# A change to a kernel

A Trainium2 kernel in raw Bass. Each change is traced through the code before it is run; then its result is given, and at the end why.

## The inputs

From the reference program:

~~~python
kernel_name = 'mk_gnn_preln_d4_gnn_r32_7f8534'
~~~

The reference program's inputs, by name, type and shape:

~~~text
x: float32 [3125, 256]
src: int32 [50000]
dst: int32 [50000]
edge_weight: float32 [50000]
L0_gnn_eps: float32 [1]
L0_gnn_W1: float32 [256, 256]
L0_gnn_b1: float32 [256]
L0_gnn_g1: float32 [256]
L0_gnn_be1: float32 [256]
L0_gnn_W2: float32 [256, 256]
L0_gnn_b2: float32 [256]
L0_gnn_g2: float32 [256]
L0_gnn_be2: float32 [256]
L1_gnn_W1: float32 [256, 256]
L1_gnn_b1: float32 [256]
L1_gnn_W2: float32 [512, 256]
L1_gnn_b2: float32 [256]
L1_gnn_Wl: float32 [512, 256]
L1_gnn_bl: float32 [256]
L1_gnn_root_idx: int32 [128]
L2_gnn_W: float32 [256, 256]
L2_gnn_b: float32 [256]
L3_gnn_W1: float32 [256, 1024]
L3_gnn_att_src1: float32 [4, 256]
L3_gnn_att_dst1: float32 [4, 256]
L3_gnn_b1: float32 [1024]
L3_gnn_gn_w: float32 [1024]
L3_gnn_gn_b: float32 [1024]
L3_gnn_gn_ms: float32 [1024]
L3_gnn_W2: float32 [1024, 256]
L3_gnn_att_src2: float32 [1, 256]
L3_gnn_att_dst2: float32 [1, 256]
L3_gnn_b2: float32 [256]
~~~

## The kernel

This version passes the check below. Parts that the changes do not touch are left out, as marked.

~~~python
from contextlib import ExitStack
import concourse.bass as bass
from concourse import mybir
ALU = mybir.AluOpType
ACT = mybir.ActivationFunctionType
F32 = mybir.dt.float32
BF16 = mybir.dt.bfloat16
I32 = mybir.dt.int32
U32 = mybir.dt.uint32
U16 = mybir.dt.uint16
AX_X = mybir.AxisListType.X
N = 3125
Q = 125
NB = N // Q
# ... lines 15 to 32 left out
HALF = [(0, 13), (13, 12)]
COLS = [nj * Q for j0, nj in HALF]
# ... lines 35 to 40 left out
PB = NB // PARTS
# ... lines 42 to 44 left out
def slots_of(units):
    slot, width, count, prior = [], [], [], []
    at, user, uses = 0, {}, [0] * 4
    for i, (g, part) in enumerate(units):
        w = 2 if PG[g][1] > 2 else 1
        at += at % w
        first = at % 4
# ... lines 52 to 59 left out
        at = (at + w) % 4
# ... lines 61 to 65 left out
STEPS = 2 * HEADS
LCR = 6
HCR = 6
TR = 4
# ... lines 70 to 75 left out
class Chain:
# ... lines 77 to 80 left out
    def mark(self, ins):
        self.n += 1
        ins.then_inc(self.sem, 1)
    def join(self, but=0):
# ... lines 85 to 88 left out
    def loop(self, trips, per):
        with self.eng.Fori(0, trips) as iv:
            n0 = self.n
# ... lines 92 to 96 left out
def gnn_stack(nc, x, src, dst, edge_weight, eps0, W01, b01, g01, be01, W02, b02, g02, be02,
              W11, b11, W12, b12, Wl1, bl1, root_idx, W2, b2, W31, as31, ad31, b31, gnw, gnb, gnms,
              W32, as32, ad32, b32, out):
    with ExitStack() as ctx:
        sems = {}
        def S(name):
            if name not in sems:
                sems[name] = ctx.enter_context(nc.semaphore(name))
            return sems[name]
# ... lines 106 to 111 left out
        WCH = [(h0 * Q + o, w) for h, (h0, nh) in enumerate(HALF) for o, w in CHUNKS[h]]
# ... lines 113 to 121 left out
        R = sb("R", [128, 4 * N])
        PT = sb("PT", [128, 4 * 4 * Q])
# ... lines 124 to 127 left out
        LW = COLS[0]
# ... lines 129 to 133 left out
        CSTF = [PT[:, 0:2 * PW], B[:, 0:2 * PW]]
# ... lines 135 to 144 left out
        tmp = [PT[:, s * 2 * D:(s + 1) * 2 * D] for s in range(2)]
        pjunk = PT[:, 4 * D:4 * D + 4 * Q]
        LC = [R[:, TR * LW + s * HW:TR * LW + (s + 1) * HW].bitcast(U16) for s in range(LCR)]
        TT = [R[:, s * LW:(s + 1) * LW] for s in range(TR)]
# ... lines 149 to 162 left out
        denB = wB[:, CT * NYC * 6:CT * NYC * 6 + COLS[1]]
        den_of = [PT[:, 0:LW] for k in range(STEPS - 2)] + [Xf[:, 2 * LW:3 * LW], denB, PT[:, 0:LW], denB]
# ... lines 165 to 170 left out
        ident = sb("ident", [128, 128])
        ones = sb("ones", [128, 128])
# ... lines 173 to 194 left out
        dcol = sb("dcol", [128, HALF[0][1]])
# ... lines 196 to 206 left out
        landed = PT[:, 800:800 + NMG]
# ... lines 208 to 224 left out
        bminf = PT[:, 900:900 + NMG]
        tnum = PT[:, 1000:1000 + NMG]
        rsel = PT[:, 0:len(PG) * NMG].rearrange("p (g t) -> p g t", g=len(PG))
# ... lines 228 to 240 left out
        ps = ctx.enter_context(nc.psum_tensor("ps", [128, 8, 512], F32))
        block = ctx.enter_context(nc.Block())
        NCH = [(n0, min(4 * Q, N - n0)) for n0 in range(0, N, 4 * Q)]
        JP = [(j, min(2, NB - j)) for j in range(0, NB, 2)]
        CB = [(j, min(4, NB - j)) for j in range(0, NB, 4)]
        NE = HALF[0][1]
# ... lines 247 to 249 left out
        EARLY = [(j, half) for j in range(NE) for half in range(2)]
        LATE = [(j, half) for half in range(2) for j in range(NE, NB)]
        ES = 3
        HE = [len(EARLY[i::ES]) if i < ES else 0 for i in range(HCR)]
        EB = [t.bitcast(U16) for t in (Fb[:, 2 * LW:2 * LW + HW], wB[:, 0:HW], R[:, TR * LW + LCR * HW:TR * LW + (LCR + 1) * HW])]
        macc0 = [PT[:, 0:LW], wA[:, 0:COLS[1]]]
        FE = wA[:, COLS[1]:COLS[1] + KT * 4 * Q].rearrange("p (k n) -> p k n", k=KT)
        EARLY_S = {13: 0, 15: 1, 17: 2, 18: 3}
        EARLY_MAX = {}
        for j in range(14, NB):
            n0 = sum(len(v) for v in EARLY_MAX.values())
            EARLY_MAX[j] = range(n0, n0 + 1)
        BESIDE = sum(len(v) for v in EARLY_MAX.values())
        XAT = {LCR + 7 + 2 * i: (i * 5 * D, (i + 1) * 5 * D) for i in range(NB // 5)}
        GT = (STEPS - 2) // 2 * KT
        WS = 3
        WSLOT = [(c % WS) * CT * 4 * Q for c in range(len(WCH))]
        WBLK = [n0 // Q for n0, nn in WCH] + [NB]
        NL0, NTR = 4 * len(PUNITS), PB * len(PUNITS)
        def items(k):
            layer, h = divmod(k, 2)
            if layer:
# ... lines 272 to 284 left out
        for k in range(LAYERS):
            at = 1 if k + 1 < 4 else 2
            for it in items(k):
                AUX.append((it, k))
                PLAN[k + 1][min(at, NB - 1)].append(len(AUX) - 1)
                at += 1
            if k == 1:
                AUX.append(("rootr2", None))
                PLAN[2][at].append(len(AUX) - 1)
# ... lines 294 to 323 left out
        HT = PT[:, :].rearrange("p (s k n) -> p s k n", s=2, k=KT)
# ... lines 325 to 337 left out
                return 1 + len(PAIRS_OF[half])
            return 1 + 3 * len(CHUNKS[half]) + (len(MGROUPS[half]) + 1 if k < STEPS - 2 else 0)
        PRE = [len(MGROUPS[0]) + 1, len(MGROUPS[1]) + 1]
        aux0 = [sum(PRE) + sum(results(i) for i in range(k)) for k in range(STEPS)]
        pre2 = aux0[-1] + results(STEPS - 1)
        aux0 += [pre2 + sum(PRE), pre2 + sum(PRE) + results(STEPS)]
        YN = STEPS // 2 * KT * NYC
        def yn(k, c, co):
            return (k // 2) * KT * NYC + (k % 2) * KT * len(CHUNKS[0]) + c * KT + co
        DPE = STEPS - 2
        DQ = [(1, 0, 2 * Q), (1, 1, 0)]
        def first_of(p):
            return len(MGROUPS[p % 2]) + 1 if p < STEPS - 2 else 0
        def sum_count(q):
            k, j = divmod(q, NB)
            return (NB // 2 if j % 2 else NB - NB // 2) * k + j // 2
        denQ = PT[:, LW:LW + 3 * Q]
        def den_span(k):
            return (0, 0) if k < DPE else (0, COLS[k % 2])
        def den_adds(q):
            k, j = divmod(q, NB)
            return sum(NB for i in range(k) if den_span(i)[1]) + (j if k < STEPS + 2 and den_span(k)[1] else 0)
        EVS = [7, 6]
        ev0 = [sum(EVS[i % 2] for i in range(k)) for k in range(STEPS + 3)]
        LAND = 4
        PART = [(0, 112), (112, Q)]
        ZREG = 64
        ORDER = [MG - 1, 1, 2, 0]
        LNP = [(0, 0, NB), (1, 0, NB)] + [(l,) + HALF[h] for l in (2, 3) for h in range(2)]
# ... lines 367 to 373 left out
        def _(sp):
# ... lines 375 to 387 left out
            for i in range(NB + ZQ):
                if i >= ZQ:
                    sp.wait_ge(S(f"zeroed{i % ZQ}"), 16 * (i // ZQ))
                    sp.sem_inc(S("zero_ok"), 1)
                if i < NB:
                    sp.dma_start(flat[i], zero).then_inc(S(f"zeroed{i % ZQ}"), 16)
            def pair_load(i):
                g, part = PUNITS[i]
                j0, nb = PG[g]
                if part == 0:
                    windows = sp.value_load(rneed[0:1, g:g + 1], min_val=1, max_val=NMG)
                    sp.wait_ge(S("rounds_done"), windows)
                    sp.sem_inc(S("begun"), 1)
# ... lines 401 to 437 left out
            for q in range(4 * NB):
                k, j = divmod(q, NB)
                c0, w = HALF[k % 2][0] * Q, COLS[k % 2]
# ... lines 441 to 443 left out
            for q in range(4 * NB, 6 * NB):
                k, j = divmod(q, NB)
                c0, w = HALF[k % 2][0] * Q, COLS[k % 2]
# ... lines 447 to 450 left out
            def lc_load(r, j, half):
                sp.dma_start(LC[r % LCR][:, 0:COLS[half]], ct_d[j, :, HALF[half][0] * Q:HALF[half][0] * Q + COLS[half]])\
# ... lines 453 to 467 left out
            def result_out(p, i):
                y0 = first_of(p) + 1 + len(CHUNKS[p % 2])
                if y0 <= i < y0 + 2 * len(CHUNKS[p % 2]):
                    y_store(p, (i - y0) // KT, (i - y0) % KT)
                if p < STEPS - 2 and i == first_of(p) - 1:
# ... lines 473 to 477 left out
            for r in range(LCR, len(LATE)):
                sp.wait_ge(S("l3_max"), len(EARLY) + r - LCR + 1)
# ... lines 480 to 505 left out
            def wide_load(c):
                n0, nn = WCH[c]
# ... lines 508 to 511 left out
            sp.wait_ge(S("l3_den"), den_adds(STEPS * NB))
# ... lines 513 to 542 left out
        def _(pool):
# ... lines 544 to 566 left out
            for k in range(NMG):
                if k % 2 == 0:
                    pool.wait_ge(S("merged"), k // 2 + 1)
                if k < ZREG:
                    blocks = pool.value_load(bneed[0:1, k:k + 1], min_val=1, max_val=NB)
                    pool.wait_ge(S("zero_ok"), blocks)
                    pool.sem_inc(S("begun"), 1)
# ... lines 574 to 582 left out
                elif k:
                    one = pool.value_load(rwait[0:1, 0, k - 1:k], min_val=32, max_val=32 * (NMG // LAND))
                    pool.wait_ge(S(f"first_two{(k - 1) % LAND}"), one)
                    pool.sem_inc(S("begun"), 1)
                    pool.wait_ge(S(f"last_two{(k - 1) % LAND}"), one)
                    pool.sem_inc(S("begun"), 1)
                    two = pool.value_load(rwait[0:1, 1, k - 2:k - 1], min_val=32, max_val=32 * (NMG // LAND))
                    pool.wait_ge(S(f"last_two{(k - 2) % LAND}"), two)
                    pool.sem_inc(S("begun"), 1)
                for n, i in enumerate(ORDER):
                    if n == 2 and k >= 2:
                        last_two(k - 2)
                        pool.sem_inc(S("rounds_done"), 1)
# ... lines 596 to 598 left out
                    pool.indirect_dma_start(pairs, bass.IndirectOffsetOnAxis(ap=key_u[:, c:c + 1], axis=0),
                                            val[:, c, :], None, compute_op=ALU.add)\
                        .then_inc(S(f"{'first' if n < 2 else 'last'}_two{k % LAND}"), 16)
            for k in range(NMG - 2, NMG):
                first_two(k)
                last_two(k)
                pool.sem_inc(S("rounds_done"), 1)
# ... lines 606 to 616 left out
            def den_sum(q):
# ... lines 618 to 623 left out
                if j >= 2:
                    pool.dma_start(den_d[a][k % 2], TT[q % TR][:, 4 * Q:w], accum_op=ALU.add).then_inc(S(f"den_sum{a}"), 16)
# ... lines 626 to 628 left out
                pool.dma_start(den_d[a][k % 2], TT[q % TR][:, 4 * Q:w]).then_inc(S(f"den_sum{a}"), 16)
            def den_back(p, a):
                w = COLS[p % 2]
                pool.wait_ge(S(f"den_sum{a}"), 16 * sum_count((p + 1) * NB + a))
                if a == 0:
                    pool.wait_ge(S("aux_full"), aux0[p - 1] + first_of(p - 1) + 1 if p else sum(PRE))
                    pool.dma_start(PT[:, 4 * Q:w], den_d[0][p % 2]).then_inc(S("den_back"), 16)
                    return
                pool.wait_ge(S("den_back"), 32 * p + 16)
                pool.dma_start(PT[:, 4 * Q:w], den_d[1][p % 2], accum_op=ALU.add).then_inc(S("den_back"), 16)
            pool.wait_ge(S("aux_pe"), NAUX)
            g.memset(R[96:128, 0:TR * LW], 0.0).then_inc(S("rows_clear"), 1)
# ... lines 641 to 654 left out
        def _(pe):
            mm = nc.tensor.matmul
# ... lines 657 to 686 left out
            tr = nc.tensor.transpose
            pe.wait_ge(S("need_raw"), 1)
            tr(ps[0:1, 7, 0:ECC], bmax[0:ECC, 0:1], ident[0:ECC, 0:ECC])
            tr(ps[0:1, 7, ECC:2 * ECC], bmin[0:ECC, 0:1], ident[0:ECC, 0:ECC]).then_inc(S("needT"), 1)
# ... lines 691 to 744 left out
            def l0_chunk(i, c):
# ... lines 746 to 748 left out
                for k in range(KT):
# ... lines 750 to 757 left out
                    for m in own:
                        at = (j0 + m - part * PB) * Q - o
# ... lines 760 to 793 left out
            def aux_item(a):
# ... lines 795 to 797 left out
                if it == "norms":
# ... lines 799 to 801 left out
                    for f in range(CT):
                        last = mm(ps[:, 7, HEADS:HEADS + 1], ones[:, :], vsb[:, f:f + 1], start=f == 0, stop=f == CT - 1,
                                  skip_group_check=True)
# ... lines 805 to 827 left out
                else:
# ... lines 829 to 841 left out
                    for m in range(nb):
                        b = b0 + m
                        for f in range(KT):
                            last = mm(ps[0:Q, 7, m * D:(m + 1) * D], src_[:, f, b * Q:(b + 1) * Q], w[:, f, :],
                                      start=f == 0, stop=f == KT - 1 and layer < 2)
                        if layer == 2:
                            last = mm(ps[0:Q, 7, m * D:(m + 1) * D], cn[h][0:Q, b * Q:(b + 1) * Q], bcs[0:Q, 3, :],
                                      start=False, stop=True)
                last.then_inc(S("aux_pe"), 1)
            def early_scores(g):
# ... lines 852 to 858 left out
                for j in range(j0, j0 + nj):
                    for f in range(KT):
                        last = mm(ps[0:Q, 6, j * 2 * HEADS:(j + 1) * 2 * HEADS], FE[:, f, (j - j0) * Q:(j - j0 + 1) * Q],
                                  va[:, f, :], start=f == 0, stop=f == KT - 1, skip_group_check=True)
                last.then_inc(S("ald_mm"), 1)
            def step_unit(q):
# ... lines 865 to 880 left out
                for f in range(KT):
                    for c, (o, w) in enumerate(CHUNKS[half]):
                        bank, at = bank_of(f, c)
# ... lines 884 to 888 left out
                        last = mm(ps[:, bank, at:at + w], rows[0:Q, j, f * 128:(f + 1) * 128], TL[q % TS][0:Q, o:o + w],
                                  start=j == 0 and at == 0, stop=j == NB - 1, skip_group_check=c == 3)
                last.then_inc(S("l12_pe"), 1)
                if k == 0:
                    if j == 0:
                        pe.wait_ge(S("aux_dve"), 1)
                    for f in range(KT):
                        last = mm(ps[:, 7, f:f + 1], H[0:Q, j, f * 128:(f + 1) * 128], pick[0:Q, j:j + 1],
                                  start=j == 0 and f == 0, stop=j == NB - 1, skip_group_check=True)
# ... lines 898 to 911 left out
            def score_columns(j0, nj):
                for j in range(j0, j0 + nj):
                    for k in range(KT):
                        last = mm(ps[0:Q, 6, j * 2 * HEADS:(j + 1) * 2 * HEADS], F[:, k, j * Q:(j + 1) * Q],
# ... lines 916 to 931 left out
            def aux_bank(a, two, first):
                n = a - 1 if two and not first else a
                if n > 0:
                    pe.wait_ge(S("aux_free"), n)
                return 6 + a % 2 if two else 7
            def max_columns(half, g, bank, acc=macc):
                b0, nb = MGROUPS[half][g]
                for b in range(nb):
                    last = tr(ps[0:Q, bank, b * Q:(b + 1) * Q],
                                               acc[half][0:Q, (b0 + b) * Q:(b0 + b + 1) * Q], ident[0:Q, 0:Q])
                last.then_inc(S("aux_full"), 1)
            def uv_columns(n, half, bank):
                nj = HALF[half][1]
                pe.wait_ge(S("uv_made"), n + 1)
                tr(ps[0:2 * nj, bank, 0:Q], uvc[0:Q, 0:2 * nj], ident[0:Q, 0:Q])\
                    .then_inc(S("aux_full"), 1)
            def prelude_first(a0, sem, n, n0, acc):
# ... lines 949 to 953 left out
                uv_columns(n0, 0, aux_bank(a0 + PRE[0] - 1, True, False))
            def prelude_second(a0, sem, n, n0, acc, i):
# ... lines 956 to 959 left out
                    pe.wait_ge(S(sem), n)
                if i < PRE[1] - 1:
                    max_columns(1, i, bank, acc)
                else:
                    uv_columns(n0 + 1, 1, bank)
            def den_columns(p, bank):
                j0, nj = HALF[p % 2]
                d0, d1 = den_span(p)
                if p < DPE:
                    pe.wait_ge(S("den_back"), 32 * (p + 1))
                    d0, d1 = 4 * Q, COLS[p % 2]
                else:
                    pe.wait_ge(S("l3_den"), den_adds(NB * (p + 1)))
                for b in range(d0 // Q, d1 // Q):
                    last = mm(ps[0:Q, bank, b:b + 1], den_of[p][0:Q, b * Q:(b + 1) * Q], ones[0:Q, 0:1],
                              start=True, stop=True, skip_group_check=True)
                if p < DPE:
                    pe.wait_ge(S("den_out"), p + 1)
                    for i in range(DQ[p % 2][0]):
                        last = tr(ps[0:Q, bank, (i + 1) * 128:(i + 2) * 128], denQ[:, i * Q:(i + 1) * Q], ident[:, :])
                last.then_inc(S("aux_full"), 1)
            def den_row(p, c, bank):
                o, w = CHUNKS[p % 2][c]
                if c == 0:
                    pe.wait_ge(S("den_inverted"), p + 1)
                for b in range(o // Q, (o + w) // Q):
                    last = tr(ps[:, bank, b * Q - o:(b + 1) * Q - o], dcol[0:Q, b:b + 1].to_broadcast([Q, 128]),
                              ident[0:Q, 0:Q])
                last.then_inc(S("aux_full"), 1)
            def project(p, c, co, bank):
# ... lines 990 to 993 left out
                for f in range(KT):
                    last = mm(ps[:, bank, 0:w], w31[:, f, m:m + 128], aggT[0][:, f, o:o + w], start=f == 0, stop=f == KT - 1)
                last.then_inc(S("aux_full"), 1)
            def result(p, i, two=False):
                if not 0 <= i < results(p):
                    return
                g = first_of(p)
                y0 = g + 1 + len(CHUNKS[p % 2])
                bank = aux_bank(aux0[p] + i, two, i == 0)
# ... lines 1003 to 1013 left out
                    project(p, (i - y0) // KT, (i - y0) % KT, bank)
            def unit(q, rows):
                k, j = divmod(q, NB)
                half = k % 2
                pe.wait_ge(S("l3_t"), q + 1)
                for f in range(KT):
                    for c, (o, w) in enumerate(CHUNKS[half]):
                        bank, at = bank_of(f, c)
                        if j == 0 and k not in (0, STEPS) and bank < 6:
                            pe.wait_ge(S("agg_ev"), ev0[k - 1] + bank + 1)
                        if j == 0 and bank == 6 and f == 0 and 0 < k <= DPE:
                            pe.wait_ge(S("den_out"), k)
                        if j == 0 and bank == 6 and f == 0:
                            pe.wait_ge(S("aux_free"), PRE[0] if k == 0 else aux0[k - 1] if k < STEPS else pre2 + PRE[0])
                        last = mm(ps[:, bank, at:at + w], rows[0:Q, j, f * 128:(f + 1) * 128], TT[q % TR][0:Q, o:o + w],
                                  start=j == 0 and at == 0, stop=j == NB - 1, skip_group_check=c == 3)
                if k < DPE:
                    if j == 0 and k:
                        pe.wait_ge(S("den_out"), k)
                    nb, first, at = DQ[half]
                    for c in range(4):
                        last = mm(ps[c * 32:(c + 1) * 32, 6, at:at + nb * Q], ones[0:Q, 0:32],
                                  TT[q % TR][0:Q, c * nb * Q:(c + 1) * nb * Q],
                                  start=j == 0 and first == 1, stop=j == NB - 1, skip_group_check=True)
                last.then_inc(S("l3_pe"), 1)
            prelude_first(0, "l3_max", len(EARLY) + len(LATE) // 2, 0, macc0)
            for q in range(STEPS * NB):
                unit(q, Bn)
                if q < NB:
                    prelude_second(0, "l3_max", 2 * NB, 0, macc0, q - 1)
                else:
                    result(q // NB - 1, q % NB - 2)
            for i in range(results(STEPS - 1)):
                result(STEPS - 1, i, True)
            pe.wait_ge(S("agg_ev"), ev0[STEPS])
            pe.wait_ge(S("va_made"), 1)
            def wide_block(n, slot, b, t0, t1):
                for t in range(t0, t1):
                    last = mm(ps[0:Q, n % 4, 0:D + 2], slot[:, t, b * Q:(b + 1) * Q], w32[:, t, :], start=t == 0, stop=False)
                if t1 == CT:
                    mm(ps[0:Q, n % 4, 0:D], ones[0:1, 0:Q], bcs[0:1, 4, :], start=False, stop=True).then_inc(S("ring_pe"), 1)
            n = 0
            for c, (n0, nn) in enumerate(WCH):
# ... lines 1057 to 1069 left out
            def out_pair(p, n, bank):
# ... lines 1071 to 1073 left out
                for m in range(nb):
                    for f in range(KT):
                        last = tr(ps[0:Q, bank, m * D + f * 128:m * D + (f + 1) * 128],
                                                   aggT[1][:, f, (b0 + m) * Q:(b0 + m + 1) * Q], ident[:, :])
                last.then_inc(S("aux_full"), 1)
            def out_result(p, i, two=False):
                if not 0 <= i < results(p):
                    return
                bank = aux_bank(aux0[p] + i, two, i == 0)
# ... lines 1083 to 1096 left out
        def _(act):
            a = nc.scalar.activation
            act.wait_ge(S("edgeT"), 1)
            a(wgt.rearrange("p (c i) -> p i c", i=EA), ps[0:Q, 5, 0:EC].rearrange("p (i c) -> p i c", i=EA), ACT.Copy)\
# ... lines 1101 to 1114 left out
            for n, (what, g, x_) in enumerate(HW_SEQ):
                j, nj = CB[g]
                act.wait_ge(S("ring_pe"), base["hw"] + n + 1)
                if what == "turn":
                    a(HT[:, g % 2, x_, 0:nj * Q], ps[:, n % 4, 0:nj * Q], ACT.Copy).then_inc(S("ring_ev"), 1)
                else:
                    nb = hw_blocks(g, x_)
                    a(H[0:Q, x_:x_ + nb, :].rearrange("p j f -> p (j f)"), ps[0:Q, n % 4, 0:nb * D], ACT.Copy)\
# ... lines 1123 to 1134 left out
            for i, (g, part) in enumerate(PUNITS):
# ... lines 1136 to 1139 left out
                for b in range(PB):
                    n = PB * i + b
                    act.wait_ge(S("tr_pe"), n + 1)
                    a(wst[0:Q, b, 0:nb * Q], ps[0:Q, 4 + 2 * (n % 2), 0:nb * Q], ACT.Copy)
                    a(cst[0:Q, b, 0:nb * Q], ps[0:Q, 5 + 2 * (n % 2), 0:nb * Q], ACT.Copy).then_inc(S("tr_ev"), 1)
# ... lines 1145 to 1148 left out
            def normalise_features(bn, src_, buf):
# ... lines 1150 to 1152 left out
                for n0, nn in NCH:
                    for c in range(KT):
                        a(buf[:, c, n0:n0 + nn], src_[:, c, n0:n0 + nn], ACT.Relu, scale=aff[:, 2, c:c + 1],
                          bias=aff[:, 3, c:c + 1]).then_inc(S(bn + "_done"), 1)
            def batch_norm(y, bn, buf, bias):
                n = 0
                for n0, nn in NCH:
                    for c in range(KT):
                        act.wait_ge(S("ring_pe"), base[y] + n + 1)
                        a(buf[:, c, n0:n0 + nn], ps[:, n % 4, 0:nn], ACT.Identity, bias=cols[:, bias, c:c + 1])\
# ... lines 1163 to 1171 left out
            def evac_f0(k):
# ... lines 1173 to 1175 left out
                for c, (o, w) in enumerate(CHUNKS[k % 2]):
                    if c < 3:
# ... lines 1178 to 1180 left out
                        else:
                            a(dst, src_, ACT.Copy).then_inc(S("evA"), 1)
# ... lines 1183 to 1186 left out
                    else:
                        a(aggL[:, :, o:o + w], ps[:, 6, 0:KT * Q].rearrange("p (k q) -> p k q", k=KT), ACT.Copy)\
# ... lines 1189 to 1193 left out
            for q in range(4 * NB, 6 * NB):
                n = q - 4 * NB
                k, j = divmod(q, NB)
                w = COLS[k % 2]
# ... lines 1198 to 1201 left out
                a(TL[q % TS][0:Q, 0:w], C16[n % CS][0:Q, 0:w], ACT.Copy).then_inc(S("cast"), 1)
# ... lines 1203 to 1213 left out
            def exp_unit(q):
                k, j = divmod(q, NB)
                w = COLS[k % 2]
                act.wait_ge(S("l3_a"), q + 1)
                t = TT[q % TR][0:Q, 0:w]
                s2 = asc[0:Q, 2, (k // 2) * NB + j:(k // 2) * NB + j + 1] if k < STEPS else asb[0:Q, 2, j:j + 1]
                a(t, t, ACT.Exp, bias=s2).then_inc(S("l3_exp"), 1)
            def evac_step(k, dst):
# ... lines 1222 to 1224 left out
                if 1 <= k < STEPS:
                    act.wait_ge(S("aux_full"), aux0[k - 1] + first_of(k - 1) + 1 + 3 * len(CHUNKS[(k - 1) % 2]))
                if k == STEPS + 1:
                    act.wait_ge(S("aux_full"), aux0[k])
                for f in range(KT):
                    for c, (o, w) in enumerate(CHUNKS[k % 2][0:3]):
                        a(dst[:, f, o:o + w], ps[:, bank_of(f, c)[0], 0:w], ACT.Copy).then_inc(S("agg_ev"), 1)
                if k % 2 == 0:
                    a(dst[:, :, 12 * Q:13 * Q], ps[:, 6, 0:KT * Q].rearrange("p (k q) -> p k q", k=KT), ACT.Copy)\
                        .then_inc(S("agg_ev"), 1)
                if k < DPE:
                    nb, first, at = DQ[k % 2]
                    a(denQ[:, 0:nb * Q], ps[:, 6, at:at + nb * Q], ACT.Copy).then_inc(S("den_out"), 1)
            for q in range(STEPS * NB):
                exp_unit(q)
                if q >= NB and q % NB == 2:
                    evac_step(q // NB - 1, aggT[0])
            act.wait_ge(S("gn_var"), 1)
            a(aff[:, 1, 0:GT], aff[:, 0, 0:GT], ACT.Sqrt).then_inc(S("gn_std"), 1)
            evac_step(STEPS - 1, aggT[0])
            act.wait_ge(S("gn_aff"), 1)
            def wide_normalise(c, n0, nn):
                act.wait_ge(S(f"wide_in{c % WS}"), 16 * (c // WS + 1))
# ... lines 1248 to 1255 left out
            def wide_evac(n):
                act.wait_ge(S("ring_pe"), base["z3"] + n + 1)
                a(H[0:Q, n, :], ps[0:Q, n % 4, 0:D], ACT.Copy)
                a(asb[0:Q, 0, n:n + 1], ps[0:Q, n % 4, D:D + 1], ACT.Identity, scale=kb[0:Q, 0, HEADS:HEADS + 1],
                  bias=small[0:Q, 1:2])
                a(ald[0:Q, n, 0:2], ps[0:Q, n % 4, D:D + 2], ACT.Copy).then_inc(S("ring_ev"), 1)
            for c, (n0, nn) in enumerate(WCH):
                wide_normalise(c, n0, nn)
# ... lines 1264 to 1274 left out
        def _(dve):
            v_ = nc.vector
            tt, ts, stt, cp = v_.tensor_tensor, v_.tensor_scalar, v_.scalar_tensor_tensor, v_.tensor_copy
            link = Chain(dve, S("dve_chain"))
            v_.memset(R[:, 0:2 * ROW // ZR], 0.0).then_inc(S("zero_made"), 1)
            link.mark(v_.memset(val, 0.0))
            link.mark(v_.memset(keyd, 0.0))
            link.mark(v_.memset(small[:, 1:2], 0.5))
            for t in WSTF + CSTF[1:]:
                link.mark(v_.memset(t[96:128, :], 0.0))
            v_.memset(PT[96:128, :], 0.0).then_inc(S("stage_clear"), 1)
            v_.memset(ones[:, :], 1.0).then_inc(S("ones_made"), 1)
# ... lines 1287 to 1293 left out
            link.mark(v_.tensor_reduce(out=bmin[0:ECC, 0:1], in_=e2, axis=AX_X, op=ALU.min))
            v_.tensor_reduce(out=bmax[0:ECC, 0:1], in_=e2, axis=AX_X, op=ALU.max).then_inc(S("need_raw"), 1)
            link.mark(v_.tensor_reduce(out=span[0:ECC, 0:1], in_=e1, axis=AX_X, op=ALU.max))
            link.mark(v_.tensor_reduce(out=span[0:ECC, 1:2], in_=e1[:, 0:3 * Q], axis=AX_X, op=ALU.max))
            link.mark(v_.tensor_reduce(out=span[0:ECC, 2:3], in_=e1[:, 0:Q], axis=AX_X, op=ALU.min))
            link(v_.tensor_reduce(out=span[0:ECC, 3:4], in_=e1[:, Q:CW], axis=AX_X, op=ALU.min))
            dve.sem_inc(S("span_made"), 1)
# ... lines 1301 to 1306 left out
            link.mark(cp(bminf[0:1, :], ps[0:1, 7, ECC:2 * ECC]))
# ... lines 1308 to 1320 left out
            link.mark(v_.memset(vals[:, :, 3], 1.0))
# ... lines 1322 to 1336 left out
            def merged(t):
# ... lines 1338 to 1343 left out
                link.mark(v_.tensor_reduce(out=val[0:Q, cc, 0], in_=sums[:, :, 0:3], axis=AX_X, op=ALU.add))
                link.mark(cp(val[0:Q, cc, 1], sums[:, :, 3]))
# ... lines 1346 to 1348 left out
            def stats_of(j):
                v_.bn_stats(st[0:Q, j, :], X[0:Q, j, :]).then_inc(S("ln_st"), 1)
            def ln_scale(l, half, fold=False):
# ... lines 1352 to 1356 left out
                link.mark(tt(L[0], s_[:, :, 1], s_[:, :, 4], ALU.add))
                link.mark(tt(L[1], s_[:, :, 1], s_[:, :, 4], ALU.subtract))
                link(tt(L[2], s_[:, :, 2], s_[:, :, 5], ALU.add))
                link.mark(ts(L[0], L[0], 0.5, None, ALU.mult))
                link.mark(tt(L[1], L[1], L[1], ALU.mult))
# ... lines 1362 to 1364 left out
                link(v_.reciprocal(L[4], L[4]))
# ... lines 1366 to 1368 left out
            link(v_.memset(later[:, :, :], 0.0))
            for t in range(NSC):
# ... lines 1371 to 1401 left out
                if t == 5 + NB:
# ... lines 1403 to 1409 left out
                    ts(epsI[0:Q, :], ident[0:Q, 0:Q], small[0:Q, 5:6], None, ALU.mult).then_inc(S("eps_made"), 1)
# ... lines 1411 to 1416 left out
            for i, (g, part) in enumerate(PUNITS):
# ... lines 1418 to 1420 left out
                for m in range(nb):
                    b = j0 + m - part * PB
                    if 0 <= b < PB:
                        dg = rows[0:Q, m, b * Q:(b + 1) * Q, 1]
                        tt(dg, dg, ident[0:Q, 0:Q], ALU.add).then_inc(S("diag"), 1)
# ... lines 1426 to 1494 left out
            def root_row(src_, leaky):
# ... lines 1496 to 1503 left out
                dve.sem_inc(S("rootb"), 1)
            def aux_in(a):
# ... lines 1506 to 1516 left out
                elif it == "root1":
                    root_row(ps[:, 7, 0:KT], True)
                    dve.sem_inc(S("aux_dve"), 1)
# ... lines 1520 to 1538 left out
                elif it[0] == "bn":
# ... lines 1540 to 1544 left out
                    dve.sem_inc(S("bn_ready"), nb)
# ... lines 1546 to 1558 left out
                else:
                    b0, nb = it[1], it[2]
                    j0 = HALF[k % 2][0] + b0
                    for m in range(nb):
                        xx = X[0:Q, j0 + m, :]
                        link.mark(stt(xx, ps[0:Q, 7, m * D:(m + 1) * D], norm[0:Q, j0 + m:j0 + m + 1], xx,
                                      ALU.mult, ALU.add))
                    link.join()
                    dve.sem_inc(S("aux_dve"), 1)
# ... lines 1568 to 1589 left out
            def count_tile(q):
                n = q - 4 * NB
                k, j = divmod(q, NB)
                h, w = k % 2, COLS[k % 2]
# ... lines 1594 to 1596 left out
                if j0 <= j < j0 + nj:
                    dg = t[:, (j - j0) * Q:(j - j0 + 1) * Q]
                    tt(dg, dg, ident[0:Q, 0:Q], ALU.subtract).then_inc(S("minus"), 1)
# ... lines 1600 to 1606 left out
            def attention_columns():
# ... lines 1608 to 1618 left out
                dve.sem_inc(S("va_made"), 1)
            def weight_norms():
                for k in range(KT):
                    link.mark(tt(vsq[:, k, :], va[:, k, 0:HEADS], va[:, k, 0:HEADS], ALU.mult))
                ab = asb[:, 2, 0:3 * CT].rearrange("p (s t) -> p s t", s=3)
                link.mark(stt(ab[:, 0, :], colw[:, 1, :], -1.0, colw[:, 1, :], ALU.mult, ALU.max))
                link.mark(stt(ab[:, 1, :], colw[:, 2, :], -1.0, colw[:, 2, :], ALU.mult, ALU.max))
# ... lines 1626 to 1628 left out
                dve.sem_inc(S("vsq_made"), 1)
            def norm_factors():
# ... lines 1631 to 1634 left out
                link.mark(ts(kb[:, 3, :], kb[:, 1, :], -2.0 + 4e-6, None, ALU.mult))
                link(v_.reciprocal(kb[:, 0, :], kb[:, 2, :]))
            def score_scales(j0, nj, n):
                dve.wait_ge(S("ald_mm"), n)
                cols8 = ps[0:Q, 6, j0 * 2 * HEADS:(j0 + nj) * 2 * HEADS].rearrange("p (j w h) -> p w h j", w=2, h=HEADS)
                for h in range(HEADS):
                    link.mark(ts(asc[0:Q, 0, h * NB + j0:h * NB + j0 + nj], cols8[:, 0, h, :], kb[0:Q, 0, h:h + 1], 0.5,
                                 ALU.mult, ALU.add))
                for row, by in ((1, 0.8), (2, 0.2)):
                    link.mark(ts(asc[0:Q, row, :].rearrange("p (h j) -> p h j", h=HEADS)[:, :, j0:j0 + nj], cols8[:, 0], by,
                                 None, ALU.mult))
                link(cp(ald[0:Q, j0:j0 + nj, :].rearrange("p j h -> p h j"), cols8[:, 1]))
            def max_unit(t, dst, score, first, done, name):
                if first:
# ... lines 1649 to 1652 left out
            def early_max(r):
                j, half = EARLY[r]
                dve.wait_ge(S(f"hc_in{r % ES}"), 16 * (r // ES + 1))
                max_unit(EB[r % ES][0:Q, 0:COLS[half]], macc0[half][0:Q, :], asc[0:Q, 0, j:j + 1], j == 0, r - 1, "l3_max")
            for q in range(LAYERS * NB):
# ... lines 1658 to 1667 left out
                for a in PLAN[k][j]:
# ... lines 1669 to 1671 left out
                    if a == LAST[1]:
                        link(v_.tensor_reduce(out=small[:, 28:30], in_=rootp[:, :, :], axis=AX_X, op=ALU.add))
# ... lines 1674 to 1681 left out
                if k == 5 and j in EARLY_S:
                    score_scales(*CBE[EARLY_S[j]], EARLY_S[j] + 1)
                    dve.sem_inc(S("asc_made"), 1)
                if k == 5 and j in EARLY_MAX:
                    for r in EARLY_MAX[j]:
                        early_max(r)
            evac_f1(LAYERS - 1)
            left = BESIDE
            for j in range(NB):
                for a in PLAN[LAYERS][j]:
                    aux_in(a)
                    if left < len(EARLY):
                        early_max(left)
                        left += 1
            ln_scale(3, 1)
            for r in range(left, len(EARLY) - 5):
                early_max(r)
            for n, (k, j, nj) in enumerate(QG):
                dve.wait_ge(S("ring_pe"), base["h5"] + n + 1)
                cp(F[:, k, j * Q:(j + nj) * Q], ps[:, n % 4, 0:nj * Q]).then_inc(S("ring_ev"), 1)
            for r in range(len(EARLY) - 5, len(EARLY)):
                early_max(r)
            score_scales(NE, NB - NE, len(CBE) + 1)
            dve.sem_inc(S("asc_made"), 1)
            def max_out(a, half, g, adc, hd, bank):
                b0, nb = MGROUPS[half][g]
                nj = HALF[half][1]
                dve.wait_ge(S("aux_full"), a + 1)
                v_.tensor_reduce(out=mcol[0:Q, 0, b0:b0 + nb], in_=ps[0:Q, bank, 0:nb * Q].rearrange("p (b q) -> p b q", q=Q),
                                 axis=AX_X, op=ALU.max).then_inc(S("aux_free"), 1)
                if b0 + nb < nj:
                    return
                dve.wait_ge(S("aux_free"), a + 1)
# ... lines 1715 to 1718 left out
                link.mark(tt(uvc[0:Q, 0:nj], adc, m1, ALU.subtract))
                link(stt(uvc[0:Q, nj:2 * nj], adc, 0.2, m1, ALU.mult, ALU.subtract))
                dve.sem_inc(S("uv_made"), 1)
            def uv_out(a, n, half, bank):
                nj = HALF[half][1]
                dve.wait_ge(S("aux_full"), a + 1)
                if n:
                    dve.wait_ge(S("uv_out"), 16 * n)
                cp(uvr[0:2 * nj, :], ps[0:2 * nj, bank, 0:Q]).then_inc(S("aux_free"), 1)
                dve.wait_ge(S("aux_free"), a + 1)
                dve.sem_inc(S("uvr_made"), 1)
# ... lines 1730 to 1736 left out
                uv_out(a + g, n, 0, 6 + (a + g) % 2)
            def prelude_second_in(a, n, adc, hd, i):
                if 0 <= i < PRE[1] - 1:
                    max_out(a + PRE[0] + i, 1, i, adc, hd, 7)
                elif i == PRE[1] - 1:
                    uv_out(a + PRE[0] + i, n, 1, 7)
            def den_inverse(a, p, bank):
                nj = HALF[p % 2][1]
                d0, d1 = den_span(p)
                dve.wait_ge(S("aux_full"), a + 1)
                if p < DPE:
                    nb = DQ[p % 2][0]
                    d0, d1 = 4 * Q, COLS[p % 2]
                    if d1:
                        link.mark(v_.reciprocal(dcol[0:Q, d0 // Q:d1 // Q], ps[0:Q, bank, d0 // Q:d1 // Q]))
                    link(v_.reciprocal(dcol[0:Q, 0:4 * nb].rearrange("p (c i) -> p i c", i=nb),
                                       ps[0:Q, bank, 128:128 * (nb + 1)].rearrange("p (i c r) -> p i c r", i=nb, c=4)[:, :, :, 0]))
                    dve.sem_inc(S("aux_free"), 1)
                else:
                    v_.reciprocal(dcol[0:Q, 0:nj], ps[0:Q, bank, 0:nj]).then_inc(S("aux_free"), 1)
                dve.wait_ge(S("aux_free"), a + 1)
                dve.sem_inc(S("den_inverted"), 1)
            def den_row_out(a, o, w, bank):
                dve.wait_ge(S("aux_full"), a + 1)
                cp(rden[:, o:o + w], ps[:, bank, 0:w]).then_inc(S("aux_free"), 1)
            def y_out(a, k, c, co, bank):
                n = yn(k, c, co)
                o, w = CHUNKS[k % 2][c]
                dve.wait_ge(S("aux_full"), a + 1)
                dve.wait_ge(S("aux_free"), a)
# ... lines 1767 to 1769 left out
                tt(yT[:, n % YR, 0:w], ps[:, bank, 0:w], rden[:, o:o + w], ALU.mult).then_inc(S("aux_free"), 1)
                dve.wait_ge(S("aux_free"), a + 1)
                dve.sem_inc(S("y_made"), 1)
                v_.bn_stats(gst[:, (k // 2) * KT + co, (k % 2) * len(CHUNKS[0]) + c, :], yT[:, n % YR, 0:w])\
                    .then_inc(S("gst_made"), 1)
            def result_in(p, i, two=False):
                if not 0 <= i < results(p):
                    return
                a = aux0[p] + i
                g = first_of(p)
# ... lines 1780 to 1792 left out
            def den_add(q):
                k, j = divmod(q, NB)
                d0, d1 = den_span(k)
                if not d1:
                    return
                n = den_adds(q)
                dve.wait_ge(S("l3_t"), q + 1)
                d, t = den_of[k][0:Q, d0:d1], TT[q % TR][0:Q, d0:d1]
                if j:
                    dve.wait_ge(S("l3_den"), n)
                    tt(d, d, t, ALU.add).then_inc(S("l3_den"), 1)
                else:
                    if k == 6:
                        dve.wait_ge(S("x_out"), 32 * len(XAT))
                    if k == STEPS + 1:
                        dve.wait_ge(S("aux_full"), aux0[k - 2] + 1)
                    cp(d, t).then_inc(S("l3_den"), 1)
            def score(q):
                k, j = divmod(q, NB)
                half, w = k % 2, COLS[k % 2]
                u = UV[k // STEPS][half]
                s8 = asc[0:Q, 1, (k // 2) * NB + j:(k // 2) * NB + j + 1] if k < STEPS else asb[0:Q, 1, j:j + 1]
                if q == 0:
                    dve.wait_ge(S("rows_clear"), 1)
                if q >= TR:
                    dve.wait_ge(S("l3_pe"), q - TR + 1)
                    if q - TR < DPE * NB:
                        dve.wait_ge(S(f"den_sum{(q - TR) % NB % 2}"), 16 * (sum_count(q - TR) + 1))
                    if den_adds(q - TR + 1):
                        dve.wait_ge(S("l3_den"), den_adds(q - TR + 1))
                if j == 0:
                    dve.wait_ge(S(f"uv_in{half}"), 16 * (k // 2 + 1))
                stt(TT[q % TR][0:Q, 0:w], u[0:Q, 0:w], s8, u[0:Q, w:2 * w], ALU.add, ALU.max).then_inc(S("l3_a"), 1)
            def weights(q):
                k, j = divmod(q, NB)
                half, w = k % 2, COLS[k % 2]
                r = len(LATE) + q
                t, lc = TT[q % TR][0:Q, 0:w], LC[r % LCR][0:Q, 0:w]
# ... lines 1831 to 1847 left out
            for r, (j, half) in enumerate(LATE):
                dve.wait_ge(S(f"lc_in{r % LCR}"), 16 * (r // LCR + 1))
                max_unit(LC[r % LCR][0:Q, 0:COLS[half]], macc0[half][0:Q, :], asc[0:Q, 0, j:j + 1], False, len(EARLY) + r,
# ... lines 1851 to 1859 left out
            def norm_vectors(t0, t1, n):
                dve.wait_ge(S("gst_made"), YN // CT * t1)
                for t in range(t0, t1):
                    link.mark(v_.bn_aggr(mv[:, t, :], gst[:, t, :, :].rearrange("p c s -> p (c s)")))
# ... lines 1864 to 1875 left out
                link(v_.reciprocal(f[1], f[1]))
# ... lines 1877 to 1884 left out
            for r in range(2 * NB):
# ... lines 1886 to 1889 left out
                max_unit(LCH[r % HCR][0:Q, 0:COLS[half]], macc[half][0:Q, :], asb[0:Q, 0, n:n + 1], n == 0, r - 1, "hmax")
            dve.wait_ge(S("hmax"), 2 * NB)
            link.mark(ts(asb[0:Q, 1, :], ald[0:Q, :, 0], 0.8, None, ALU.mult))
            link(ts(asb[0:Q, 2, :], ald[0:Q, :, 0], 0.2, None, ALU.mult))
            prelude_first_in(pre2, STEPS, ad_of(1, 0), HEADS)
            def out_in(p, i, two=False):
                if not 0 <= i < results(p):
                    return
                a = aux0[p] + i
                j0, nj = HALF[p % 2]
                bank = 6 + a % 2 if two else 7
                dve.wait_ge(S("aux_full"), a + 1)
                if i == 0:
                    v_.reciprocal(dcol[0:Q, 0:nj], ps[0:Q, bank, 0:nj]).then_inc(S("aux_free"), 1)
                    dve.wait_ge(S("aux_free"), a + 1)
                    return
                b0, nb = PAIRS_OF[p % 2][i - 1]
                for m in range(nb):
                    b = b0 + m
                    xi = X[0:Q, j0 + b, :]
                    stt(xi, ps[0:Q, bank, m * D:(m + 1) * D], dcol[0:Q, b:b + 1], xi, ALU.mult, ALU.add)\
                        .then_inc(S("x_final"), 1)
                dve.wait_ge(S("x_final"), j0 + b0 + nb)
                dve.sem_inc(S("aux_free"), 1)
# ... lines 1914 to 1944 left out
~~~

## The check

Each version is built for the chip and then run in the instruction-level simulator with its race detector on. The run must end, and the outputs must be finite and agree with the reference within bounds. A version can fail by a data race, a semaphore race, a deadlock, NaN or inf, wrong values, a read of memory that it has not written, or a refusal by the build. The simulator fills memory that was never written with NaN and refuses most reads of bytes that still belong to an earlier tile. The race detector takes semaphore waits and drains, with what follows from them, as order. Queue order serves between TensorE's matmuls and transposes, except in the row-tile case below; on another engine it does not order a compute instruction's write after an earlier compute instruction's read, whatever the distance. It also counts as data races, when nothing orders them, two engines on one PSUM bank and 32-partition quadrant, reads included; two matmuls from different row tiles of one tiling mode into one bank and quadrant; and two Pool instructions in which different Q7 cores both read or both write the same 16 partitions, the cores being counted from each operand's start partition. A wait on an engine's compute instruction covers its earlier compute instructions. Most reads of SBUF or PSUM bytes last written under another tensor's name are refused, padding included.

## Change 1, to the kernel above

~~~diff
--- before.py
+++ after.py
@@ -345,7 +345,6 @@
         def yn(k, c, co):
             return (k // 2) * KT * NYC + (k % 2) * KT * len(CHUNKS[0]) + c * KT + co
         DPE = STEPS - 2
-        DQ = [(1, 0, 2 * Q), (1, 1, 0)]
         def first_of(p):
             return len(MGROUPS[p % 2]) + 1 if p < STEPS - 2 else 0
         def sum_count(q):
@@ -353,7 +352,7 @@
             return (NB // 2 if j % 2 else NB - NB // 2) * k + j // 2
         denQ = PT[:, LW:LW + 3 * Q]
         def den_span(k):
-            return (0, 0) if k < DPE else (0, COLS[k % 2])
+            return (0, 4 * Q) if k < DPE else (0, COLS[k % 2])
         def den_adds(q):
             k, j = divmod(q, NB)
             return sum(NB for i in range(k) if den_span(i)[1]) + (j if k < STEPS + 2 and den_span(k)[1] else 0)
@@ -967,16 +966,13 @@
                 d0, d1 = den_span(p)
                 if p < DPE:
                     pe.wait_ge(S("den_back"), 32 * (p + 1))
-                    d0, d1 = 4 * Q, COLS[p % 2]
-                else:
-                    pe.wait_ge(S("l3_den"), den_adds(NB * (p + 1)))
+                    for b in range(4, nj):
+                        mm(ps[0:Q, bank, b:b + 1], PT[0:Q, b * Q:(b + 1) * Q], ones[0:Q, 0:1],
+                           start=True, stop=True, skip_group_check=True)
+                pe.wait_ge(S("l3_den"), den_adds(NB * (p + 1)))
                 for b in range(d0 // Q, d1 // Q):
                     last = mm(ps[0:Q, bank, b:b + 1], den_of[p][0:Q, b * Q:(b + 1) * Q], ones[0:Q, 0:1],
                               start=True, stop=True, skip_group_check=True)
-                if p < DPE:
-                    pe.wait_ge(S("den_out"), p + 1)
-                    for i in range(DQ[p % 2][0]):
-                        last = tr(ps[0:Q, bank, (i + 1) * 128:(i + 2) * 128], denQ[:, i * Q:(i + 1) * Q], ident[:, :])
                 last.then_inc(S("aux_full"), 1)
             def den_row(p, c, bank):
                 o, w = CHUNKS[p % 2][c]
@@ -1021,20 +1017,10 @@
                         bank, at = bank_of(f, c)
                         if j == 0 and k not in (0, STEPS) and bank < 6:
                             pe.wait_ge(S("agg_ev"), ev0[k - 1] + bank + 1)
-                        if j == 0 and bank == 6 and f == 0 and 0 < k <= DPE:
-                            pe.wait_ge(S("den_out"), k)
                         if j == 0 and bank == 6 and f == 0:
                             pe.wait_ge(S("aux_free"), PRE[0] if k == 0 else aux0[k - 1] if k < STEPS else pre2 + PRE[0])
                         last = mm(ps[:, bank, at:at + w], rows[0:Q, j, f * 128:(f + 1) * 128], TT[q % TR][0:Q, o:o + w],
                                   start=j == 0 and at == 0, stop=j == NB - 1, skip_group_check=c == 3)
-                if k < DPE:
-                    if j == 0 and k:
-                        pe.wait_ge(S("den_out"), k)
-                    nb, first, at = DQ[half]
-                    for c in range(4):
-                        last = mm(ps[c * 32:(c + 1) * 32, 6, at:at + nb * Q], ones[0:Q, 0:32],
-                                  TT[q % TR][0:Q, c * nb * Q:(c + 1) * nb * Q],
-                                  start=j == 0 and first == 1, stop=j == NB - 1, skip_group_check=True)
                 last.then_inc(S("l3_pe"), 1)
             prelude_first(0, "l3_max", len(EARLY) + len(LATE) // 2, 0, macc0)
             for q in range(STEPS * NB):
@@ -1232,9 +1218,6 @@
                 if k % 2 == 0:
                     a(dst[:, :, 12 * Q:13 * Q], ps[:, 6, 0:KT * Q].rearrange("p (k q) -> p k q", k=KT), ACT.Copy)\
                         .then_inc(S("agg_ev"), 1)
-                if k < DPE:
-                    nb, first, at = DQ[k % 2]
-                    a(denQ[:, 0:nb * Q], ps[:, 6, at:at + nb * Q], ACT.Copy).then_inc(S("den_out"), 1)
             for q in range(STEPS * NB):
                 exp_unit(q)
                 if q >= NB and q % NB == 2:
@@ -1744,16 +1727,7 @@
                 nj = HALF[p % 2][1]
                 d0, d1 = den_span(p)
                 dve.wait_ge(S("aux_full"), a + 1)
-                if p < DPE:
-                    nb = DQ[p % 2][0]
-                    d0, d1 = 4 * Q, COLS[p % 2]
-                    if d1:
-                        link.mark(v_.reciprocal(dcol[0:Q, d0 // Q:d1 // Q], ps[0:Q, bank, d0 // Q:d1 // Q]))
-                    link(v_.reciprocal(dcol[0:Q, 0:4 * nb].rearrange("p (c i) -> p i c", i=nb),
-                                       ps[0:Q, bank, 128:128 * (nb + 1)].rearrange("p (i c r) -> p i c r", i=nb, c=4)[:, :, :, 0]))
-                    dve.sem_inc(S("aux_free"), 1)
-                else:
-                    v_.reciprocal(dcol[0:Q, 0:nj], ps[0:Q, bank, 0:nj]).then_inc(S("aux_free"), 1)
+                v_.reciprocal(dcol[0:Q, 0:nj], ps[0:Q, bank, 0:nj]).then_inc(S("aux_free"), 1)
                 dve.wait_ge(S("aux_free"), a + 1)
                 dve.sem_inc(S("den_inverted"), 1)
             def den_row_out(a, o, w, bank):
@@ -1802,10 +1776,11 @@
                     dve.wait_ge(S("l3_den"), n)
                     tt(d, d, t, ALU.add).then_inc(S("l3_den"), 1)
                 else:
-                    if k == 6:
+                    if k == 2:
                         dve.wait_ge(S("x_out"), 32 * len(XAT))
-                    if k == STEPS + 1:
-                        dve.wait_ge(S("aux_full"), aux0[k - 2] + 1)
+                    p = k - 2 if k % 2 else k - 4
+                    if p >= 0:
+                        dve.wait_ge(S("aux_full"), aux0[p] + first_of(p) + 1)
                     cp(d, t).then_inc(S("l3_den"), 1)
             def score(q):
                 k, j = divmod(q, NB)
~~~

### Trace

1. The diff, hunk by hunk.
- `DQ` is deleted.
- `den_span(k)` for k < DPE becomes `(0, 4*Q)`; this changes `den_adds`, every `l3_den` count, and switches `den_add` on for steps 0..DPE-1.
- `den_columns`: for p < DPE, matmuls over `PT` blocks 4..nj-1 after `den_back`; all p wait `l3_den`; the `den_out` wait and the transposes of `denQ` go.
- `unit`: both `den_out` waits and the four column-tile matmuls into bank 6 go.
- `evac_step`: the ScalarE copy bank 6 -> `denQ` and its `den_out` increment go.
- `den_inverse`: one reciprocal over `ps[0:Q, bank, 0:nj]`.
- `den_add`, j == 0: the `x_out` wait moves from k == 6 to k == 2; an `aux_full` wait is set for p = k-2 (odd k) or k-4 (even k).

2. Numbers. Q = 125, NB = 25, COLS = [1625, 1500], LW = 1625. The passing wait `k == 6` on `x_out` marks the first use of `Xf[:, 2*LW:3*LW]`, which is `den_of[STEPS-2]`; so STEPS = 8, DPE = 6. `den_of` = PT[:, 0:LW] for k = 0..5, Xf for 6, denB for 7, PT for 8, denB for 9. The diff does not touch `den_of`.

3. Counts of `l3_den`. Every step now has a nonzero span, so `den_adds(q)` = q up to step 9. `den_add(q)` increments once per q and waits for n = q when j > 0. `den_columns(p)` waits 25(p+1); `score(q)` waits q-3. The SP wait `den_adds(STEPS*NB)` = 200 matches 8 x 25 increments. All users go through `den_adds`, and the counts agree.

4. Who writes PT[0:Q, 0:500] now? `den_add` at j == 0 runs `cp(d, t)` with `d = den_of[k][0:Q, 0:500]`, the same bytes for k = 0..5. The reader is `den_columns(p)`: `mm(..., den_of[p][0:Q, b*Q:(b+1)*Q], ...)` for b = 0..3. With one buffer, the copy of step k+1 must follow the read by `den_columns(k)`, and every add of step k+1 too.

5. When does TensorE issue `den_columns(k)`? The loop runs `unit(q, Bn)` and then `result(q // NB - 1, q % NB - 2)`. `first_of(p)` = len(MGROUPS)+1 for p < 6, and the waits `aux0[p] + first_of(p) + 1` identify item i = first_of(p) as `den_columns`. So `den_columns(0)` is issued after `unit(25 + 2 + first_of(0))`, at least `unit(29)`. That unit waits `l3_t` >= q+1, that is, for `weights` of several blocks of step 1.

6. Does anything hold the copy of step 1 behind `den_columns(0)`? k = 1: p = -1, no `aux_full` wait; k != 2, no `x_out` wait. Only `l3_t` >= 26 is waited. Does the opposite order exist? `score(q)` waits `l3_den` >= q-3; `score(29)` needs 26 increments, so the copy `den_add(25)` is complete before `score(29)`. Then `l3_a` -> `exp_unit(29)` -> `l3_exp` -> `weights(29)` (body partly left out) -> `l3_t` 30 -> `unit(29)`. `den_columns(0)` comes after `unit(29)` on TensorE whenever first_of(0) >= 2, which holds. The overwrite of step 0's sums is therefore ordered before the read: `den_columns(0)` never sees step 0's denominator for columns 0..499.

7. Are the adds after the copy ordered against that read? Let u = 27 + first_of(0) be the unit just before `den_columns(0)`. Its waits cover `den_add` up to u-4 (through `score(u)`), at best u-1 if the VectorE loop places `den_add(u-1)` before `weights(u)`. `den_columns(0)` itself waits `l3_den` >= 25 and `den_back` >= 32, neither of which covers `den_add(u)`. `den_add(u)` follows its wait `l3_t` >= u+1, so the TensorE wait on that same count cannot cover it. Conversely `den_add(u)`, `tt(d, d, t, ALU.add)`, waits only `l3_t` and `l3_den`. It could be ordered after the matmuls only if `result_in(0, first_of(0))`, with its wait `aux_full` >= a+1, stood before it on the VectorE queue. The VectorE loop is left out. The passing code ran steps 6 and 7 on separate buffers, so such a placement was never needed. Even with it, `den_add(u-1)` and nearer adds must each be covered from one side or the other. The printed lines give no edge between the nearer VectorE adds into PT[0:Q, 0:500] and the TensorE read of it: a write/read pair on SBUF without order. The Trainium skill, "Trainium Architecture — The Big Picture", states that engines run independently and only semaphores order them.

8. First step, k = 0. `macc0[0]` = PT[:, 0:LW] is read by the `max_columns` transposes of `prelude_first`. `den_add(0)` waits `l3_t` >= 1; `score(0)` waits `uv_in0`, which follows `uv_out` and its `aux_full` wait covering those transposes. That chain closes the overwrite at step 0.

9. Later steps. k = 3 waits for `den_columns(1)`, k = 4 for `den_columns(0)`, k = 5 for `den_columns(3)`; none waits for k-1. These waits fit an alternating layout (Xf, denB) that `den_of` does not give. Can they block? `den_columns(1)` is issued in step 2, before step 3 starts, so the wait is met. At k = 6 the `x_out` wait has already been passed at k = 2; where `x_out` is incremented is left out, so a stall at k = 2 cannot be judged, and it would come after step 1.

10. Removed `den_out` waits. No wait on `den_out` remains in the printed lines. `evac_step` still reads bank 6 for even k and increments `agg_ev`. In `unit`, the `agg_ev` wait applies to `bank < 6` only; the bank-6 write at j == 0 of step k+2 was held by `den_out` >= k. Step 2 at j == 0 waits `agg_ev` >= ev0[1] + bank + 1 = 8 and more, which is beyond the seventh increment of step 0, the bank-6 copy, provided a bank < 6 comes first in the loop; c = 0 is issued before c = 3. This closes.

11. `den_columns` bank and `den_inverse`. Columns 4..nj-1 and 0..3 of bank 7 are each written with `start=True, stop=True`; the bits are cleared but data stay, per the Trainium skill, "PSUM — Partial Sum Buffer". All nj columns are written before the reciprocal, which waits `aux_full`. PT[:, 500:w] is still ordered by `den_back` 32(p+1) and Pool's `aux_full` wait. Operands are legal: fp32 SBUF inputs, PSUM output. No space grows.

12. Weighing. The first fault lies in step 1: PT[0:Q, 0:500] is overwritten and accumulated by VectorE while `den_columns(0)` still has to read step 0's sums. The wrong denominators are certain on every schedule but show later. The unordered pair between an add of step 1 and the matmuls of `den_columns(0)` is met earlier, during step 1. The forecast is a data race; wrong values would follow if the unseen VectorE order happened to cover every add.

Verdict before the run: it fails with a data race (chance of passing: 2 in 100).

### Result

The version failed with a data race.

~~~text
RaceCondition: Single-core race (core 0)
WRITE(PT) without proper synchronization with prior op READ(PT) which is PE instruction #5112, but this WRITE is only synchronized with PE instructions through #5102.
Prior Instruction I-13642 :  PE Matmult wait:S[l3_den]>=25 out=[dt.float32@ps_set+3584:[[4096, 125], [1, 1]]] in=[dt.float32@ones_set:[[128, 125], [1, 1]], dt.float32@PT_set:[[2000, 125], [1, 125]]] start_tensor_calc=True stop_tensor_calc=True tile_size=(128, 128) tile_position=(0, 0) 
Current Instruction I-22009 : DVE TensorTensor wait:S[l3_den]>=33 out=[dt.float32@PT_set:[[2000, 125], [1, 500]]] in=[dt.float32@PT_set:[[2000, 125], [1, 500]], dt.float32@R_set+1625:[[12500, 125], [1, 500]]] op=AluOpType.add  update:S[l3_den]++1
~~~

## Trying a fix

Steps 4 to 7 found it: the write is `den_add(33)`, block 8 of step 1; the read is the first `l3_den` matmul of `den_columns(0)`. Both use PT. `den_of` must supply the PT, denB, Xf, denB cycle that the new k-2, k-4 and `x_out` waits already guard.

~~~diff
--- before.py
+++ after.py
@@ -162,5 +162,5 @@
         rden = wA[:, 0:LW]
         denB = wB[:, CT * NYC * 6:CT * NYC * 6 + COLS[1]]
-        den_of = [PT[:, 0:LW] for k in range(STEPS - 2)] + [Xf[:, 2 * LW:3 * LW], denB, PT[:, 0:LW], denB]
+        den_of = [[PT[:, 0:LW], denB, Xf[:, 2 * LW:3 * LW], denB][k % 4] for k in range(STEPS + 2)]
         w31 = sb("w31", [128, KT, WIDE])
         w32 = sb("w32", [128, CT, D + 2])
~~~

Step 1 now sums in denB, so PT keeps step 0's sums until step 4, which waits for `den_columns(0)`. Odd steps wait for k-2; step 6 waits for step 2. Entries 6 to 9 are unchanged, counts stay and no space is added. The risk is denB in step 1 and Xf in step 2, used earlier than before; left-out users could overlap them. The `x_out` wait at k == 2 covers the known Xf user, so a pass is likely. Chance of passing: 88 in 100.

The patched version passed the check.

The pass bears out the mapping: PT holds step 0's sums until step 4, behind `aux_full` for `den_columns(0)`. This is a cure and keeps the whole change; the patched version was not run on a chip. "Odd steps wait for k-2" fails at k = 1, where p = -1 and the block is skipped. "covers the known Xf user" rests on left-out `x_out` lines; no overlap of denB or Xf showed.

## Why change 1 failed

Deciding rule, from the check and the Trainium skill, "Trainium Architecture — The Big Picture": two engines are ordered only by semaphores; the check also counts drains. Before the change `den_span` gave `(0, 0)` to steps 0 to 5, so `den_add` skipped them; the sums of their columns 0 to 499 went through bank 6 and `denQ`, handed over by `den_out`.

A chip would be harmed (not run): step 1's `cp(d, t)` destroys step 0's sums before `den_columns(0)` reads them.

The trace in hindsight. Step 7 decided it. The message settles that the unseen VectorE order does not cover every add. It names `den_add(33)`, likely a later add than the trace's `den_add(u)`: nine matmuls (b = 4..12) fit between #5102 and #5112, so VectorE likely already covered `unit(u)`. In the printed lines that needs `score(u+4)`, and `score(37)` follows `den_add(33)`, giving u ≤ 32. "Neither of which covers `den_add(u)`" rested on left-out Pool and VectorE loops.

Step 10 is false in "held by `den_out` >= k": at step k+2 the wait was `den_out` >= k+2. Step 9 is wrong that the new waits fit an alternating layout (Xf, denB): Xf would then be written from k = 0, while the `x_out` wait stands at k == 2. In the patched version k-4 fits even steps that alternate between PT and Xf, with denB for odd steps. Step 2 inferred STEPS = 8 from `k == 6`; step 6 used the partly unprinted `weights`.

To carry over. When a per-step accumulation moves into a buffer whose reader is issued during the next step, find the next step that writes the same bytes and check that its first write waits for that reader. Check also that the reader does not itself depend on that write. Here, by the chain of step 6, a wait of step 1's copy for `den_columns(0)` on the one buffer would block, so step 1 needs another buffer. Evaluate new wait indices such as k-2 and k-4 against the actual buffer table, starting at k = 1.
